# A change to a kernel

A Trainium2 kernel in raw Bass. Each change is traced through the code before it is run; then its result is given, and at the end why.

## The inputs

From the reference program:

~~~python
kernel_name = 'mk_macaron_d2_jaxref_r8_be6ae6'
~~~

The reference program's inputs, by name, type and shape:

~~~text
L0_attn_x: float32 [16, 512, 128]
L0_attn_WQ: float32 [128, 128]
L0_attn_WK: float32 [128, 128]
L0_attn_WV: float32 [128, 128]
L0_ffn_Wg: float32 [128, 8]
L0_ffn_bg: float32 [8]
L0_ffn_W1: float32 [8, 128, 512]
L0_ffn_b1: float32 [8, 512]
L0_ffn_W2: float32 [8, 512, 128]
L0_ffn_b2: float32 [8, 128]
L1_attn_W_in: float32 [512, 128]
L1_attn_conv_w1: float32 [256, 4]
L1_attn_conv_b1: float32 [256]
L1_attn_conv_w2: float32 [256, 4]
L1_attn_conv_b2: float32 [256]
L1_attn_conv_gates: float32 [2]
L1_attn_W_x: float32 [96, 256]
L1_attn_W_dt: float32 [256, 64]
L1_attn_b_dt: float32 [256]
L1_attn_A_log: float32 [256, 16]
L1_attn_D_param: float32 [256]
L1_attn_W_out: float32 [128, 256]
L1_ffn_gate_w: float32 [128, 8]
L1_ffn_w1: float32 [8, 128, 512]
L1_ffn_b1: float32 [8, 512]
L1_ffn_w2: float32 [8, 512, 128]
L1_ffn_b2: float32 [8, 128]
L1_ffn_gamma: float32 [128]
L1_ffn_beta: float32 [128]
~~~

## The kernel

This version passes the check below. Parts that the changes do not touch are left out, as marked.

~~~python
import concourse.bass as bass
from concourse import mybir
from contextlib import ExitStack
F32 = mybir.dt.float32
BF16 = mybir.dt.bfloat16
I32 = mybir.dt.int32
U32 = mybir.dt.uint32
ALU = mybir.AluOpType
ACT = mybir.ActivationFunctionType
AX = mybir.AxisListType
P = 128
BATCH, SEQ, D = 16, 512, 128
TOKENS = BATCH * SEQ
TILES = TOKENS // P
SEQ_TILES = SEQ // P
EXPERTS, TOPK, HIDDEN = 8, 2, 512
FT = HIDDEN // P
BLOCK = 256
BANK = 512
RING = 4
# ... lines 21 to 24 left out
ROW = D + 1 + TOPK
NOWHERE = TOPK * TOKENS
SPREAD = BLOCK // P
# ... lines 28 to 33 left out
PACK = HIDDEN + FT * D + FT
# ... lines 35 to 37 left out
INNER, STATES, RANK, TAPS = 256, 16, 64, 4
DT = INNER // P
PAD = 2 * (TAPS - 1)
class Chain:
    def __init__(self, eng, sem):
        self.eng, self.sem, self.n, self.base = eng, sem, 0, None
# ... lines 44 to 49 left out
    def link(self, ins):
        ins.then_inc(self.sem, 1)
# ... lines 52 to 54 left out
        self.eng.wait_ge(self.sem, at if self.base is None else self.base + at)
# ... lines 56 to 85 left out
class Stage:
    def __init__(self, nc, name):
        self.nc, self.name, self.ctx, self.sems = nc, name, ExitStack(), []
    def sem(self, n):
        self.sems.append(self.nc.alloc_semaphore(f"{self.name}_{n}"))
        return self.sems[-1]
# ... lines 92 to 107 left out
def sequences(eng, body, chain=None, links=0, steps=BATCH, tail=1):
    turns = (steps - 3 - tail) // 2
# ... lines 110 to 118 left out
    for s in range(steps - tail, steps):
        body(s, s % 2, s // 2, False, s == steps - 1)
class Norm:
    def __init__(self, st, k, name, double=False, tiles=SEQ_TILES, cut=None):
        self.k, self.w, self.cut = k, 2 if double else 1, cut or (lambda s: (s * tiles, tiles))
        self.asked, self.logged, self.rooted, self.begun = (st.sem(f"{name}_{n}") for n in ("asked", "logged", "rooted", "begun"))
        self.stats = st.sb(f"{name}_stats", [P, tiles, 6])
        self.scaled = st.sem(f"{name}_scaled")
# ... lines 127 to 130 left out
        t0, T = self.cut(s)
        st, m, o, v, w = self.stats[:, 0:T, :], self.mean[:, 0:T], self.odd[:, 0:T], self.var[:, 0:T], self.shifted[:, :, 0:T]
# ... lines 133 to 146 left out
        T = self.cut(s)[1]
# ... lines 148 to 152 left out
        T = self.cut(s)[1]
        root, newton, shifted, rstd = (v[:, :, 0:T] for v in (self.root, self.newton, self.shifted, self.rstd))
        dve.wait_ge(self.rooted, s + 1)
        yield from chain.link(nc.vector.scalar_tensor_tensor(out=newton, in0=root, scalar=-0.5, in1=root, op0=ALU.mult, op1=ALU.mult))
        yield from chain.link(nc.vector.tensor_tensor(newton, newton, shifted, ALU.mult))
        yield from chain.link(nc.vector.scalar_tensor_tensor(out=rstd, in0=newton, scalar=1.5, in1=root, op0=ALU.add, op1=ALU.mult))
    def dve_scales(self, nc, s):
        T = self.cut(s)[1]
        return nc.vector.scalar_tensor_tensor(out=self.shift[:, 0:T], in0=self.mean[:, 0:T], scalar=-1.0, in1=self.rstd[:, self.w - 1, 0:T], op0=ALU.mult, op1=ALU.mult)
    def act_apply(self, nc, act, out, s):
        t0, T = self.cut(s)
        act.wait_ge(self.scaled, s + 1)
        for j in range(T):
            last = nc.scalar.activation(out[:, j, 0:D], rows_of(self.k.X, t0 + j), ACT.Identity, bias=self.shift[:, j:j + 1], scale=self.rstd[:, self.w - 1, j:j + 1])
        return last
class Router:
    def __init__(self, st, k, first, psT, psL, psP, sizes=None):
        self.k, self.first, self.psT, self.psL, self.psP = k, first, psT, psL, psP
        self.sizes, self.whole = sizes, sizes is not None
        T = self.tiles = max(sizes) if sizes else SEQ_TILES
        places = [P, 1, TILES] if sizes else [P, 2, T]
        self.norm = Norm(st, k, "r", double=not first, tiles=T, cut=self.cut)
# ... lines 175 to 181 stand in the diff
        self.top, self.inv = st.sb("r_top", [P, T]), st.sb("r_inv", [P, T])
        self.pv = st.sb("r_pv", [P, 2, T])
        self.hot = st.sb("r_hot", [P, T, TOPK * EXPERTS])
        self.hot_bf = st.sb("r_hot_bf", [P, T, TOPK * EXPERTS], BF16)
        self.pos = st.sb("r_pos", [P, T, TOPK * EXPERTS])
        self.run = st.sb("r_run", [P, TOPK * EXPERTS])
        self.row = st.sb("r_row", [P, T, TOPK])
        self.idx = st.sb("r_idx", places + [TOPK], I32)
    def cut(self, s):
        return (sum(self.sizes[:s]), self.sizes[s]) if self.whole else (s * self.tiles, self.tiles)
    def rows(self, s, b):
        t0, T = self.cut(s)
        return self.xn[:, 0, t0:t0 + T, :] if self.whole else self.xn[:, b, :, :]
    def ids(self, s, b):
        t0, T = self.cut(s)
        return (self.idx[:, 0, t0:t0 + T, :] if self.whole else self.idx[:, b, :, :]).rearrange("p t c -> p (t c)")
    def copies(self, s):
        return TOPK * self.cut(s)[1]
    def free(self, eng, b, turn):
        if not self.whole and not (isinstance(turn, int) and turn == 0):
            eng.wait_ge(self.scattered[b], turn * (TOPK * self.tiles * 16))
    def dve_0(self, nc, dve, chain, s, b, turn):
        k, n = self.k, self.norm
        t0, T = self.cut(s)
# ... lines 206 to 215 left out
        t0, T = self.cut(s)
# ... lines 217 to 227 left out
    def pe_1b(self, nc, pe, s, b):
        psL = self.psL(b)
        pe.wait_ge(self.turned, s + 1)
# ... lines 231 to 233 left out
    def act_1(self, nc, act, s, b):
        n = self.cut(s)[1] * P
        act.wait_ge(self.flipped, s + 1)
        if self.first:
            nc.scalar.activation(self.xnT[:, 0:n], self.psT(b)[:, 0:n], ACT.Copy).then_inc(self.turned, 1)
        else:
            nc.scalar.activation(self.xnT[:, 0:n], self.psT(b)[:, 0:n], ACT.Identity, scale=self.k.gamma[:, :], bias=self.k.beta[:, :]).then_inc(self.turned, 1)
# ... lines 241 to 244 left out
    def dve_2a(self, nc, dve, chain, s, b):
        T = self.cut(s)[1]
# ... lines 247 to 252 left out
        nc.vector.tensor_tensor(L, src, self.wide(top, T), ALU.subtract).then_inc(self.centred, 1)
    def act_2(self, nc, act, s):
        T = self.cut(s)[1]
        act.wait_ge(self.centred, s + 1)
        nc.scalar.activation(self.prob[:, 0:T, :], self.L[:, 0:T, :], ACT.Exp).then_inc(self.exped, 1)
    def dve_2b(self, nc, dve, chain, s, b):
        T = self.cut(s)[1]
# ... lines 260 to 265 left out
            yield from chain.link(nc.vector.tensor_tensor(work, prob, self.wide(pv, T), ALU.is_equal))
            yield from chain.link(nc.vector.tensor_tensor(work, work, rank, ALU.mult))
            yield from chain.link(nc.vector.tensor_reduce(top, work, AX.X, ALU.max))
            yield from chain.link(nc.vector.tensor_tensor(h, work, self.wide(top, T), ALU.is_equal))
            if c == 0:
                yield from chain.link(nc.vector.scalar_tensor_tensor(out=prob, in0=h, scalar=-4.0, in1=prob, op0=ALU.mult, op1=ALU.add))
        nc.vector.tensor_tensor(self.hot_bf[:, 0:T, :], hot, self.all4(k.small[:, SIGN:SIGN + TOPK * EXPERTS], T), ALU.mult).then_inc(self.chosen, 1)
        yield from chain.link(nc.vector.tensor_tensor(inv, self.pv[:, 0, 0:T], self.pv[:, 1, 0:T], ALU.add))
        yield from chain.link(nc.vector.reciprocal(inv, inv))
        for c in range(TOPK):
            nc.vector.scalar_tensor_tensor(out=self.rows(s, b)[:, :, D + 1 + c], in0=self.pv[:, c, 0:T], scalar=0.5, in1=inv, op0=ALU.mult, op1=ALU.mult)
    def pe_2(self, nc, pe, s, b):
        psP, W, T = self.psP(b), TOPK * EXPERTS, self.cut(s)[1]
        pe.wait_ge(self.chosen, s + 1)
        for j in range(T + 1):
            for i in range(j):
                last = nc.tensor.matmul(psP[:, j * W:(j + 1) * W], self.k.ones[:, :], self.hot_bf[:, i, :], start=(i == 0), stop=(j == T and i == T - 1))
            if j < T:
                last = nc.tensor.matmul(psP[:, j * W:(j + 1) * W], self.k.before[:, :], self.hot_bf[:, j, :], start=(j == 0), stop=True)
        last.then_inc(self.placed, 1)
    def dve_2c(self, nc, dve, chain, s, b):
        k, W, T = self.k, TOPK * EXPERTS, self.cut(s)[1]
# ... lines 288 to 294 stand in the diff
    def dve_start(self, nc):
        return nc.vector.tensor_copy(self.run[:, :], self.k.small[:, BASE:BASE + TOPK * EXPERTS])
    def links(self):
        return (3, 2, 11 + 2, 3) if self.first else (3 + 1, 1, 11 + 2, 3)
    def pool_start(self, pool):
        self.last_row = pool.to_reg(DUMP - 1)
    def pool(self, pool, s, b):
        for i in range(self.copies(s)):
            self.pool_one(pool, s, b, i)
    def pool_one(self, pool, s, b, i):
        if i == 0:
            pool.wait_ge(self.rowed, s + 1)
            pool.sem_inc(self.taken, 1)
        pool.indirect_dma_start(out=self.k.xslots[:, :], out_offset=bass.IndirectOffsetOnAxis(ap=self.ids(s, b)[:, i:i + 1].bitcast(U32), axis=0),
                                in_=self.rows(s, b)[:, i // 2, :], in_offset=None, bounds_check=self.last_row, oob_is_err=False).then_inc(self.scattered[0 if self.whole else b], 16)
    def dve_tables(self, nc, dve, chain, st):
        k, E = self.k, EXPERTS
        names = "n1 start length nblk end before ones".split()
        n1, start, length, nblk, end, before, ones = (st.sb(f"r_{n}", [P, E]) for n in names)
        count_i = st.sb("r_count_i", [P, E], I32)
        owner, late = (st.sb(f"r_{n}", [P, NBLK, E]) for n in ("owner", "late"))
        of_block, row_f = st.sb("r_of_block", [P, NBLK]), st.sb("r_row_f", [P, NBLK])
# ... lines 317 to 322 left out
        chain(nc.vector.tensor_tensor(counts[:, :], self.run[:, :], k.small[:, BASE:BASE + TOPK * E], ALU.subtract))
# ... lines 324 to 333 left out
        nc.vector.tensor_copy(k.pad_row[:, :], nblk[:, :]).then_inc(self.tabled, 1)
# ... lines 335 to 339 left out
        chain(nc.vector.tensor_tensor(before[:, :], end[:, :], nblk[:, :], ALU.subtract))
        chain(nc.vector.tensor_tensor(owner[:, :, :], per_block(before[:, :]), numbers, ALU.is_le))
# ... lines 342 to 344 left out
        chain(nc.vector.tensor_scalar(before[:, :], before[:, :], float(-BLOCK), float(-DUMP), ALU.mult, ALU.add))
        chain(nc.vector.tensor_tensor(start[:, :], start[:, :], before[:, :], ALU.add))
# ... lines 347 to 364 left out
    def sp_pads(self, nc, sp, empty, cleared):
        sp.wait_ge(self.tabled, 1)
# ... lines 367 to 370 left out
        for r in at:
            sp.dma_start(self.k.xslots[bass.ds(r, BLOCK), :].rearrange("(p r) d -> p (r d)", p=P), empty).then_inc(self.zeroed, 16)
        if not self.first:
            self.sp_landed(sp)
        sp.wait_ge(self.zeroed, EXPERTS * 16)
# ... lines 376 to 380 left out
class Take:
    def __init__(self, st, k, source, tiles=SEQ_TILES, cut=None):
        self.k, self.source, self.cut = k, source, cut or (lambda s: (s * tiles, tiles))
        self.arrived = [st.sem(f"t_arrived{i}") for i in range(2)]
        self.taken, self.summed = st.sem("t_taken"), st.sem("t_summed")
        self.store = st.sb("t_rows", [P, 2, tiles, TOPK * D])
    def load(self, eng, s):
        t0, T = self.cut(s)
        if s >= 2:
            eng.wait_ge(self.taken, s - 1)
        rows = self.source[t0 * TOPK * P:(t0 + T) * TOPK * P, :].rearrange("(t p c) d -> p t (c d)", p=P, c=TOPK)
        eng.dma_start(self.store[:, s % 2, 0:T, :], rows).then_inc(self.arrived[s % 2], 16)
    def pe(self, nc, pe, s, b, turn, out):
        T = self.cut(s)[1]
        pe.wait_ge(self.arrived[b], turn * 16 + 16)
        if not (isinstance(s, int) and s == 0):
            pe.wait_ge(self.taken, s)
# ... lines 398 to 401 left out
    def dve_sum(self, nc, dve, s, total):
        t0, T = self.cut(s)
        x = self.k.X[:, bass.ds(t0, T), :]
        dve.wait_ge(self.summed, s + 1)
        nc.vector.tensor_tensor(x, x, total[:, 0:T * D].rearrange("p (a d) -> p a d", a=T), ALU.add).then_inc(self.taken, 1)
        dve.wait_ge(self.taken, s + 1)
    def dve(self, nc, dve, chain, s, b, turn):
        t0, T = self.cut(s)
# ... lines 410 to 413 left out
        dve.sem_inc(self.taken, 1)
STEPS = [SEQ_TILES, SEQ_TILES] + [2 * SEQ_TILES] * (TILES // SEQ_TILES // 2 - 1)
def route_stage(nc, k, name, source, first, x=None, here=(), blank=(), w=None):
    with Stage(nc, name) as st:
        st.sems.extend(here)
        psT, psL, psP = st.pb("psT", [P, 2 * SEQ_TILES * P]), st.pb("psL", [P, 2, BANK]), st.pb("psP", [P, BANK])
        R = Router(st, k, first, lambda b: psT[:, :], lambda b: psL[:, b % 2, :], lambda b: psP[:, :], STEPS)
        G = Take(st, k, source, max(STEPS), R.cut) if source is not None else None
        psG = st.pb("psG", [P, 2 * SEQ_TILES * D]) if G else None
        empty = st.sb("empty", [P, SPREAD * ROW])
        blanked, linked, cleared, loaded, gated, exped = map(st.sem, ("blanked", "linked", "cleared", "loaded", "gated", "exped"))
# ... lines 425 to 431 left out
        def _(dve):
# ... lines 433 to 435 left out
            clear_rows(nc, empty[:, :]).then_inc(cleared, 1)
            chain(R.dve_start(nc))
            def stats(s):
                if G:
                    G.dve_sum(nc, dve, s, psG)
# ... lines 441 to 454 left out
            if w:
# ... lines 456 to 459 left out
                for dt in range(DT):
# ... lines 461 to 488 left out
        def _(pe):
            if G:
                G.pe(nc, pe, 0, 0, 0, psG)
                G.pe(nc, pe, 1, 1, 0, psG)
            R.pe_1a(nc, pe, 0, 0)
            R.pe_1b(nc, pe, 0, 0)
            for s in range(last + 1):
                if s < last:
                    R.pe_1a(nc, pe, s + 1, s + 1)
                if G and s + 2 <= last:
                    G.pe(nc, pe, s + 2, s % 2, (s + 2) // 2, psG)
# ... lines 500 to 508 left out
        def _(sp):
# ... lines 510 to 521 left out
            if G:
                for s in range(last + 1):
                    G.load(sp, s)
            R.sp_pads(nc, sp, empty[:, :], cleared)
            if blank:
                sp.wait_ge(blanked, 16 * len(blank))
def end_stage(nc, k, source, out):
    with Stage(nc, "end") as st:
        G = Take(st, k, source)
        linked, added, saved = st.sem("linked"), st.sem("added"), st.sem("saved")
        block = st.block()
        @block.vector
        def _(dve):
            chain = Chain(dve, linked)
            def one(s, b, turn, first, last):
                straight(G.dve(nc, dve, chain, s, b, turn))
# ... lines 538 to 540 left out
        def _(sp):
            for s in range(BATCH):
                G.load(sp, s)
# ... lines 544 to 550 left out
    t0, T = sum(STEPS[:s]), STEPS[s]
    eng.dma_start(k.X[:, t0:t0 + T, :], x[t0 * P:(t0 + T) * P, :].rearrange("(t p) d -> p t d", p=P)).then_inc(here[s], 16)
def load_stage(nc, k, x, here, consts, l0_bg, gate_w, gamma, beta):
    with Stage(nc, "load") as st:
        loaded, zeroed, cleared = map(st.sem, ("loaded", "zeroed", "cleared"))
        empty = st.sb("empty", [P, SPREAD * ROW])
        token_i, slot_i = st.sb("token_i", [P, TILES], I32), st.sb("slot_i", [P, SPREAD], I32)
        raw = st.sb("raw", [P, 3 * P])
        counted = st.sem("counted")
        block = st.block()
        @block.gpsimd
        def _(pool):
            nc.gpsimd.iota(token_i[:, :], pattern=[[TOPK * P, TILES]], base=0, channel_multiplier=TOPK)
            nc.gpsimd.iota(slot_i[:, :], pattern=[[1, SPREAD]], base=0, channel_multiplier=SPREAD).then_inc(counted, 1)
# ... lines 565 to 575 left out
        def _(act):
            act.wait_ge(cleared, 1)
            act.dma_start(k.xslots[DUMP:DUMP + BLOCK, :].rearrange("(p r) d -> p (r d)", p=P), empty[:, :]).then_inc(zeroed, 16)
            act.wait_ge(zeroed, 16)
        @block.vector
        def _(dve):
            nc.vector.memset(k.ones[:, :], 1.0)
            clear_rows(nc, empty[:, :]).then_inc(cleared, 1)
            dve.wait_ge(counted, 1)
# ... lines 585 to 587 left out
            nc.vector.tensor_copy(k.before[:, :], raw[:, 0:P])
            nc.vector.tensor_copy(k.causal[:, :], raw[:, P:2 * P])
            nc.vector.tensor_copy(k.ident_bf[:, :], raw[:, 2 * P:3 * P])
def blocks_stage(nc, k, name, pack, down_bias, gelu, target, affine=False):
    with Stage(nc, name) as st:
        sem, sb, pb = st.sem, st.sb, st.pb
        w_ready = [sem(f"w_ready{i}") for i in range(RING)]
        x_ready = [sem(f"x_ready{i}") for i in range(RING)]
        stored = [sem(f"stored{i}") for i in range(RING)]
        x_flipped, xT_ready, h_summed, h_ready, y_summed, y_biased, y_ready, weighed, g_ready, sent = map(
            sem, ("x_flipped", "xT_ready", "h_summed", "h_ready", "y_summed", "y_biased", "y_ready", "weighed", "g_ready", "sent"))
        W = sb("W", [P, RING, PACK])
# ... lines 600 to 621 left out
        def _(sp):
            def load(j, q, waits):
# ... lines 624 to 631 left out
                sp.dma_start(W[:, q, :], pack[bass.ds(e, 1), :, :].rearrange("a p n -> (a p) n")).then_inc(w_ready[q], 16)
# ... lines 633 to 651 left out
        def _(pe):
# ... lines 653 to 657 left out
            def one(j, q, t):
# ... lines 659 to 661 left out
                for f in range(FT):
                    nc.tensor.matmul(psH[:, f, 0:BLOCK], W[:, q, f * P:(f + 1) * P], xT[:, b, :], start=True, stop=True).then_inc(h_summed, 1)
# ... lines 664 to 667 left out
                for f in range(FT):
                    pe.wait_ge(h_ready, j * FT + f + 1)
                    for s in range(SPREAD):
                        last = nc.tensor.matmul(psY[:, b, s * D:(s + 1) * D], H[:, b, f, s * P:(s + 1) * P], W[:, q, HIDDEN + f * D:HIDDEN + (f + 1) * D],
# ... lines 672 to 676 left out
        def _(act):
            with act.Fori(0, TURNS) as t:
                for q in range(RING):
                    b = q % 2
                    for f in range(FT):
                        act.wait_ge(h_summed, (t * RING + q) * FT + f + 1)
                        nc.scalar.activation(H[:, b, f, :], psH[:, f, 0:BLOCK], gelu, bias=W[:, q, HIDDEN + FT * D + f:HIDDEN + FT * D + f + 1]).then_inc(h_ready, 1)
# ... lines 684 to 715 left out
def attention_stage(nc, k, wqkv, source):
    with Stage(nc, "att") as st:
        sem, sb, pb = st.sem, st.sb, st.pb
        w_ready, linked, normed, flipped, turned, q_summed, k_summed, v_summed, qk_ready, v_ready = map(
            sem, ("w_ready", "linked", "normed", "flipped", "turned", "q_summed", "k_summed", "v_summed", "qk_ready", "v_ready"))
        scored, topped, exped, p_flipped, p_turned, summed, added, holed, cleared = map(
            sem, ("scored", "topped", "exped", "p_flipped", "p_turned", "summed", "added", "holed", "cleared"))
        W = sb("W", [P, 3, P])
# ... lines 724 to 729 left out
        empty = sb("empty", [P, SPREAD * ROW])
# ... lines 731 to 733 left out
        psR = pb("psR", [P, SEQ])
        G = Take(st, k, source)
        N = Norm(st, k, "n")
        R = Router(st, k, True, lambda b: psT[:, :], lambda b: psR[:, 0:4 * EXPERTS], lambda b: psR[:, 256:])
# ... lines 738 to 740 left out
        def _(sp):
            sp.dma_start(W[:, :, :], wqkv).then_inc(w_ready, 16)
            for s in range(BATCH):
                G.load(sp, s)
            R.sp_pads(nc, sp, empty[:, :], cleared)
# ... lines 746 to 757 left out
        def _(pe):
# ... lines 759 to 766 left out
            def project_qk(s):
                pe.wait_ge(turned, s + 1)
                if positive(s):
                    pe.wait_ge(v_ready, s)
                nc.tensor.matmul(psQ[:, :], W[:, 0, :], xnT[:, :], start=True, stop=True).then_inc(q_summed, 1)
                nc.tensor.matmul(psT[:, :], W[:, 1, :], xnT[:, :], start=True, stop=True).then_inc(k_summed, 1)
            def project_v(s):
                pe.wait_ge(qk_ready, s * 2 + 1)
                for j in range(ST):
                    ins = nc.tensor.matmul(psQ[:, j * P:(j + 1) * P], xnT[:, j * P:(j + 1) * P], W[:, 2, :], start=True, stop=True)
# ... lines 777 to 792 left out
            def weigh(s, b, i):
                t = s * ST + i
                pe.wait_ge(p_turned, t + 1)
                if i == 0:
                    pe.wait_ge(v_ready, s + 1)
# ... lines 798 to 802 left out
            def body(s, b, turn, first, last):
                for i in range(ST):
# ... lines 805 to 816 left out
                    if i == 0 and there(s, -2):
                        if there(s, 1):
                            pe.wait_ge(turned, s + 2)
                        R.pe_1a(nc, pe, s - 2, b)
                    if i == 1:
                        if there(s, -2):
                            if positive(s - 2):
                                pe.wait_ge(R.rowed, s - 2)
# ... lines 825 to 843 left out
            pe.wait_ge(R.rowed, s - 1)
# ... lines 845 to 849 left out
            pe.wait_ge(R.rowed, s)
# ... lines 851 to 853 left out
        def _(act):
# ... lines 855 to 857 left out
            def turn_rows(s):
                act.wait_ge(flipped, s + 1)
                nc.scalar.activation(xnT[:, :], psT[:, :], ACT.Copy).then_inc(turned, 1)
# ... lines 861 to 865 left out
            def project_v(s, b):
                act.wait_ge(v_summed, s + 1)
                nc.scalar.activation(V[:, b, :, :], psQ[:, :].rearrange("p (a d) -> p a d", a=4), ACT.Copy).then_inc(v_ready, 1)
# ... lines 869 to 926 left out
        def _(dve):
            chain = Chain(dve, linked)
            clear_rows(nc, empty[:, :]).then_inc(cleared, 1)
            chain(R.dve_start(nc))
            def stats(s, b, turn):
                yield from G.dve(nc, dve, chain, s, b, turn)
# ... lines 933 to 957 left out
            def body(s, b, turn, first, last):
                before, ahead, older = there(s, -1), there(s, 2), there(s, -2)
                weave(then(mask(s, 0), finish(s - 1, 2) if before else ()), stats(s + 2, b, turn + 1) if ahead else iter(()))
                straight(mask(s, 1))
                if before:
# ... lines 963 to 965 left out
                weave(then(mask(s, 2), finish(s, 0)), normalize(s + 2) if ahead else iter(()), R.dve_2b(nc, dve, chain, s - 2, b) if older else iter(()))
                weave(then(mask(s, 3), finish(s, 1), R.dve_2c(nc, dve, chain, s - 2, b) if older else ()),
                      R.dve_0(nc, dve, chain, s - 1, 1 - b, turn - 1 + b) if before else iter(()))
            sequences(dve, body, chain, 2 * (3 * ST + 2 + 4 + 3 + 4 + sum(R.links())), tail=3)
            s, b = BATCH - 1, 1
            straight(finish(s, 2), R.dve_2a(nc, dve, chain, s - 1, 0), finish(s, 3))
            weave(R.dve_2b(nc, dve, chain, s - 1, 0), renormalize(s))
            weave(R.dve_2c(nc, dve, chain, s - 1, 0), R.dve_0(nc, dve, chain, s, b, s // 2))
            straight(R.dve_2a(nc, dve, chain, s, b), R.dve_2b(nc, dve, chain, s, b), R.dve_2c(nc, dve, chain, s, b))
            R.dve_tables(nc, dve, chain, st)
def scan_stage(nc, k, source):
    with Stage(nc, "ssm") as st:
        sem, sb, pb = st.sem, st.sb, st.pb
        Win, Wtap, Wx, Wdt, Wout, col, A, diag, mixer = k.Win, k.Wtap, k.Wx, k.Wdt, k.Wout, k.col, k.A, k.diag, k.mixer
        xn = sb("xn", [P, 4, D])
        hT = sb("hT", [P, PAD + SEQ])
        pre = sb("pre", [P, 2 * DT, SEQ])
        absv, soft = pre[:, 0:DT, :], pre[:, DT:, :]
        zs, xc, delta = (sb(n, [P, 2, DT, SEQ]) for n in ("zs", "xc", "delta"))
        low = sb("low", [RANK + 2 * STATES, SEQ])
        v, rest = sb("v", [P, DT, SEQ]), sb("rest", [P, DT, SEQ])
# ... lines 987 to 993 stand in the diff
        empty = dA[:, 0, :, :].rearrange("p a t -> p (a t)")[:, 0:SPREAD * ROW]
        psA, psX, ux = pb("psA", [P, SEQ]), pb("psX", [P, DT, SEQ]), pb("ux", [P, DT, SEQ])
        psR, psY = pb("psR", [P, SEQ]), pb("psY", [P, DT, SEQ])
        bc_ready, rows_out = [sem(f"bc_ready{i}") for i in range(SLOTS)], sem("rows_out")
        G, N = Take(st, k, source), Norm(st, k, "n")
        R = Router(st, k, False, lambda b: psR[:, :], lambda b: psR[:, 0:4 * EXPERTS], lambda b: psR[:, 256:])
        linked, setup, normed, flipped, turned, fronted, emptied, z_fronted, z_done, silu_done, mixes, mixed = map(
            sem, "linked setup normed flipped turned fronted emptied z_fronted z_done silu_done mixes mixed".split())
        projected, low_ready, one_ready, dt_summed, v_half, v_ready, abs_ready, u_ready, l_ready, rest_ready, sized, delta_ready, ux_ready = map(
            sem, "projected low_ready one_ready dt_summed v_half v_ready abs_ready u_ready l_ready rest_ready sized delta_ready ux_ready".split())
        dA_ready, dBx_half, dBx_done, h_half, h_ready, hc_ready, y_summed, y_ready, out_summed, added, cleared = map(
            sem, "dA_ready dBx_half dBx_done h_half h_ready hc_ready y_summed y_ready out_summed added cleared".split())
        block = st.block()
        LAST = BATCH - 1
        there = lambda s: 0 <= s < BATCH
        fronts = [psX[:, 0, :], psX[:, 1, :], ux[:, 0, :], ux[:, 1, :]], [psY[:, 0, :], psY[:, 1, :]]
        def at_least(eng, signal, count):
            if count > 0:
                eng.wait_ge(signal, count)
        @block.sync
        def _(sp):
            def spread(s, b):
                sp.wait_ge(low_ready, s + 1)
                sp.dma_start(k.bc_rows[b], low[RANK:, :]).then_inc(rows_out, 16)
                sp.wait_ge(rows_out, s * 16 + 16)
                both = k.bc_rows[b].rearrange("(a k n) t -> a k n t", a=1, k=2)
                for c in range(CHUNKS):
                    if s > 0 or c >= SLOTS:
                        sp.wait_ge(hc_ready, s * NB + (c - SLOTS + 1) * CHUNK)
                    sp.dma_start(BC[:, c % SLOTS, :, :, :], both[:, :, c * CHUNK:(c + 1) * CHUNK, :].to_broadcast([P, 2, CHUNK, SEQ])).then_inc(bc_ready[c % SLOTS], 16)
                if s + 3 < BATCH:
                    G.load(sp, s + 3)
            for s in range(3):
                G.load(sp, s)
            for s in range(BATCH):
                spread(s, s % 2)
            R.sp_pads(nc, sp, empty, cleared)
# ... lines 1031 to 1040 stand in the diff
                at_least(pe, v_ready, s)
                for j in range(ST):
                    last = nc.tensor.transpose(psA[:, j * P:(j + 1) * P], xn[:, j, :], k.ident[:, :])
# ... lines 1044 to 1052 stand in the diff
                last.then_inc(fronted, 1)
            def conv_z(s, dt, out):
                if s > 0:
                    pe.wait_ge(emptied if dt == 0 else z_done, s * 4 + 4 if dt == 0 else s * DT + 1)
                nc.tensor.matmul(out, Win[:, INNER + dt * P:INNER + (dt + 1) * P], hT[:, PAD:PAD + SEQ], start=True, stop=True).then_inc(z_fronted, 1)
            def mix(s):
                pe.wait_ge(silu_done, s + 1)
                pe.wait_ge(z_done, s * DT + DT)
                for dt, out in enumerate((psA, psR)):
# ... lines 1062 to 1068 stand in the diff
                pe.wait_ge(mixed, s * DT + DT)
                for dt in range(DT):
                    last = nc.tensor.matmul(psA[0:RANK + 2 * STATES, :], Wx[:, dt, :], xc[:, b, dt, :], start=(dt == 0), stop=(dt == DT - 1))
                last.then_inc(projected, 1)
            def steps(s, dt):
                if dt == 0:
                    pe.wait_ge(low_ready, s + 1)
                else:
                    pe.wait_ge(v_half, s + 1)
                nc.tensor.matmul(psA[:, :], Wdt[:, dt * P:(dt + 1) * P], low[0:RANK, :], start=True, stop=True).then_inc(dt_summed, 1)
            def out(s):
                pe.wait_ge(y_ready, s + 1)
                pe.wait_ge(G.taken, min(s + 4, BATCH))
                for j in range(ST):
                    for dt in range(DT):
                        last = nc.tensor.matmul(psR[:, j * P:(j + 1) * P], v[:, dt, j * P:(j + 1) * P], Wout[:, dt, :], start=(dt == 0), stop=(dt == DT - 1))
                last.then_inc(out_summed, 1)
            def total(s, b, n):
                pe.wait_ge(hc_ready, s * NB + n + 1)
                if n == 0:
                    at_least(pe, y_ready, s)
                if n == SKIP:
                    for dt in range(DT):
                        nc.tensor.matmul(psY[:, dt, :], diag[:, dt, :], xc[:, b, dt, :], start=False, stop=False)
                for dt in range(DT):
                    last = nc.tensor.matmul(psY[:, dt, :], k.ident[:, :], HC[:, n % RP, dt, :], start=(n == 0), stop=(n == NB - 1))
                last.then_inc(y_summed, 1)
            def logits(s):
                pe.wait_ge(added, s + 1)
                pe.wait_ge(mixed, min(s + 3, BATCH) * DT)
                at_least(pe, R.rowed, s)
                R.pe_1a(nc, pe, s, s % 2)
            def places(s):
                pe.wait_ge(added, min(s + 2, LAST))
                R.pe_2(nc, pe, s, s % 2)
            pe.wait_ge(setup, 1)
            gather(0)
            flip(0)
            gather(1)
            for g in range(4):
                conv(0, g, fronts[0][g])
            for dt in range(DT):
                conv_z(0, dt, fronts[1][dt])
            mix(0)
            project(0, 0)
# ... lines 1114 to 1119 stand in the diff
                for n in range(NB):
                    if n == 0 and before:
                        total(s - 1, 1 - b, NB - 2)
                        total(s - 1, 1 - b, NB - 1)
                    if n >= 2:
# ... lines 1125 to 1152 stand in the diff
            pe.wait_ge(R.rowed, LAST)
            out(LAST)
            logits(LAST)
            R.pe_1b(nc, pe, LAST, 1)
            R.pe_2(nc, pe, LAST, 1)
        @block.scalar
        def _(act):
            def to_hT(s):
                act.wait_ge(flipped, s + 1)
# ... lines 1162 to 1167 stand in the diff
                act.wait_ge(z_fronted, s * DT + 1)
                at_least(act, y_ready, s - 1)
                nc.scalar.activation(zs[:, b, 0, :], front[0], ACT.Silu).then_inc(z_done, 1)
                act.wait_ge(emptied, s * 4 + 4)
                nc.scalar.activation(pre[:, :, :], pre[:, :, :], ACT.Silu).then_inc(silu_done, 1)
                act.wait_ge(z_fronted, s * DT + 2)
                nc.scalar.activation(zs[:, b, 1, :], front[1], ACT.Silu).then_inc(z_done, 1)
                act.preload_act_table_set("natural_log_exp_and_others")
            def to_xc(s, b):
                for dt, front in enumerate((psA, psR)):
                    act.wait_ge(mixes, s * DT + dt + 1)
                    nc.scalar.activation(xc[:, b, dt, :], front[:, :], ACT.Copy).then_inc(mixed, 1)
            def to_low(s):
                act.wait_ge(projected, s + 1)
                at_least(act, rows_out, s * 16)
                nc.scalar.activation(low[:, :], psA[0:RANK + 2 * STATES, :], ACT.Copy).then_inc(low_ready, 1)
            def soften(s):
                for dt in range(DT):
                    act.wait_ge(dt_summed, s * DT + dt + 1)
                    nc.scalar.activation(absv[:, dt, :], psA[:, :], ACT.Abs, bias=col[:, dt, 2:3]).then_inc(abs_ready, 1)
                    nc.scalar.activation(v[:, dt, :], psA[:, :], ACT.Relu, bias=col[:, dt, 2:3]).then_inc(v_half if dt == 0 else v_ready, 1)
                act.wait_ge(abs_ready, s * DT + DT)
# ... lines 1190 to 1196 stand in the diff
                if n == 0:
                    act.wait_ge(delta_ready, s + 1)
                at_least(act, h_ready, s * NB + n - RA + 1)
                for dt in range(DT):
                    last = nc.scalar.activation(dA[:, n % RA, dt, 1:], delta[:, b, dt, 1:], ACT.Exp, scale=A[:, dt, n:n + 1])
                last.then_inc(dA_ready, 1)
            def normal(s):
                N.act_apply(nc, act, xn, s).then_inc(normed, 1)
            act.preload_act_table_set("natural_log_exp_and_others")
            act.wait_ge(setup, 1)
            N.act_root(nc, act, 0)
            normal(0)
            to_hT(0)
            for g in range(4):
                empty(0, g, fronts[0][g])
            silu(0, 0, fronts[1])
            to_xc(0, 0)
            to_low(0)
# ... lines 1215 to 1221 stand in the diff
                b = s % 2
                before, after, later = there(s - 1), there(s + 1), there(s + 2)
                for n in range(NB):
                    if n + 2 < NB:
# ... lines 1226 to 1255 stand in the diff
            R.act_2(nc, act, LAST)
        @block.gpsimd
        def _(pool):
            R.pool_start(pool)
            for s in range(BATCH):
                for n in range(NB):
                    pool.wait_ge(h_ready, s * NB + n + 1)
                    if s < LAST or n + 1 < NB:
                        pool.wait_ge(dBx_done, s * NB + n + 2)
                    at_least(pool, y_summed, s * NB + n - RP + 1)
                    nc.gpsimd.tensor_tensor(HC[:, n % RP, :, :], H[:, n % RH, :, :], BC[:, n // CHUNK % SLOTS, 1, n % CHUNK:n % CHUNK + 1, :].to_broadcast([P, DT, SEQ]), ALU.mult).then_inc(hc_ready, 1)
                    if n >= 8 and there(s - 2):
                        R.pool_one(pool, s - 2, s % 2, n - 8)
            R.pool(pool, LAST - 1, 0)
            R.pool(pool, LAST, 1)
        @block.vector
        def _(dve):
            chain = Chain(dve, linked)
            small = Between()
            def take(s):
                G.dve_sum(nc, dve, s, psR)
            def normalize(s):
# ... lines 1278 to 1282 left out
            def lengthen(s):
                dve.wait_ge(l_ready, s + 1)
                dve.wait_ge(rest_ready, s + 1)
                nc.vector.tensor_tensor(rest[:, :, :], absv, rest[:, :, :], ALU.add).then_inc(sized, 1)
            def weigh(s, b):
                dve.wait_ge(sized, s + 1)
                dve.wait_ge(v_ready, s + 1)
                nc.vector.tensor_tensor(delta[:, b, :, :], rest[:, :, :], v[:, :, :], ALU.add).then_inc(delta_ready, 1)
                dve.wait_ge(delta_ready, s + 1)
                at_least(dve, dBx_done, s * NB)
                nc.vector.tensor_tensor(ux[:, :, :], delta[:, b, :, :], xc[:, b, :, :], ALU.mult).then_inc(ux_ready, 1)
            def gated(s, b):
                dve.wait_ge(y_summed, s * NB + NB)
                dve.wait_ge(z_done, s * DT + DT)
                nc.vector.tensor_tensor(v[:, :, :], psY[:, :, :], zs[:, b, :, :], ALU.mult).then_inc(y_ready, 1)
            def add(s):
                dve.wait_ge(out_summed, s + 1)
                four = k.X[:, bass.ds(s * ST, ST), :]
                nc.vector.tensor_tensor(four, four, psR[:, :].rearrange("p (a d) -> p a d", a=ST), ALU.add).then_inc(added, 1)
                dve.wait_ge(added, s + 1)
            def state(s, n):
# ... lines 1304 to 1309 left out
                at_least(dve, h_half, m)
                nc.vector.tensor_tensor(psX[:, 0, :], ux[:, 0, :], BC[:, c % SLOTS, 0, n % CHUNK, :], ALU.mult).then_inc(dBx_half, 1)
                small.step()
                at_least(dve, h_ready, m)
# ... lines 1314 to 1317 left out
                at_least(dve, hc_ready, m - RH + 1)
# ... lines 1319 to 1331 left out
            lengthen(0)
            weigh(0, 0)
            for s in range(BATCH):
                b = s % 2
                before, after, later, older = there(s - 1), there(s + 1), there(s + 2), there(s - 2)
                for n in range(NB):
                    state(s, n)
                    if n == 1 and before:
                        gated(s - 1, 1 - b)
                    if n == 2 and later:
                        take(s + 2)
                        small.begin(N.dve_stats(nc, chain, s + 2))
                    if n == 3 and before:
                        add(s - 1)
                        small.begin(R.norm.dve_stats(nc, chain, s - 1))
                    if n == 5 and later:
# ... lines 1348 to 1350 left out
                    if n == 6 and before:
                        small.begin(R.dve_0(nc, dve, chain, s - 1, 1 - b, (s - 1) // 2))
                    if n == 12 and before:
                        small.begin(R.dve_2a(nc, dve, chain, s - 1, 1 - b))
                    if n == 13 and after:
                        correct(s + 1)
                    if n == 14 and after:
                        lengthen(s + 1)
                    if n == 13 and before:
                        small.begin(R.dve_2b(nc, dve, chain, s - 1, 1 - b))
                    if n == 15 and after:
                        weigh(s + 1, 1 - b)
            small.finish()
            gated(LAST, 1)
            straight(R.dve_2c(nc, dve, chain, LAST - 1, 0))
            add(LAST)
            clear_rows(nc, empty).then_inc(cleared, 1)
            straight(R.norm.dve_stats(nc, chain, LAST))
            straight(R.dve_0(nc, dve, chain, LAST, 1, LAST // 2))
            straight(R.dve_2a(nc, dve, chain, LAST, 1))
            straight(R.dve_2b(nc, dve, chain, LAST, 1))
            straight(R.dve_2c(nc, dve, chain, LAST, 1))
            R.dve_tables(nc, dve, chain, st)
def macaron_kernel(nc, x, consts, l0_pack, l1_pack, l0_b2, l1_b2, wqkv, l0_bg, l0_wg, l1_wg, gamma, beta, w_in, taps, w_x, w_dt, w_out, col, conv_gates, out):
    k = Core()
    with ExitStack() as ctx:
# ... lines 1377 to 1380 left out
        k.before = sb("before", [P, P], BF16)
# ... lines 1382 to 1392 left out
        k.Win, k.Wtap, k.diag = sb("Win", [P, 2 * INNER]), sb("Wtap", [P, 2, TAPS, INNER]), sb("diag", [P, DT, P])
        k.mixer = sb("mixer", [P, 2, P])
        k.Wx, k.Wdt, k.Wout = sb("Wx", [P, DT, RANK + 2 * STATES]), sb("Wdt", [RANK, INNER]), sb("Wout", [P, DT, D])
        k.col, k.gates, k.A = sb("col", [P, DT, 4 + STATES]), sb("gates", [P, 2]), sb("A", [P, DT, STATES])
# ... lines 1397 to 1411 left out
def kernel(**inputs):
    import numpy as np
    import concourse.bacc as bacc
    from concourse.bass_utils import run_bass_kernel_spmd as run
# ... lines 1416 to 1430 left out
    two = lambda v: v.reshape(DT, P, -1).transpose(1, 0, 2)
# ... lines 1432 to 1455 left out
    return run(nc, [given], core_ids=[0]).results[0]["out"].reshape(BATCH, SEQ, D)
~~~

## The check

Each version is built for the chip and then run in the instruction-level simulator with its race detector on. The run must end, and the outputs must be finite and agree with the reference within bounds. A version can fail by a data race, a semaphore race, a deadlock, NaN or inf, wrong values, a read of memory that it has not written, or a refusal by the build. The simulator fills memory that was never written with NaN and refuses most reads of bytes that still belong to an earlier tile.

## Change 1, to the kernel above

~~~diff
--- before.py
+++ after.py
@@ -175,7 +175,7 @@
         self.normed, self.flipped, self.turned, self.scored, self.centred = map(st.sem, ("r_normed", "r_flipped", "r_turned", "r_scored", "r_centred"))
         self.exped, self.chosen, self.placed, self.rowed, self.taken = map(st.sem, ("r_exped", "r_chosen", "r_placed", "r_rowed", "r_taken"))
         self.scattered = [st.sem(f"r_scattered{i}") for i in range(1 if self.whole else 2)]
-        self.zeroed, self.tabled = st.sem("r_zeroed"), st.sem("r_tabled")
+        self.zeroed, self.tabled, self.counted = st.sem("r_zeroed"), st.sem("r_tabled"), st.sem("r_counted")
         self.xn = st.sb("r_xn", places + [ROW])
         self.xnT = st.sb("r_xnT", [P, T * P])
         self.L, self.prob, self.work = (st.sb(f"r_{n}", [P, T, EXPERTS]) for n in ("L", "prob", "work"))
@@ -288,7 +288,7 @@
         psP, pos, row = self.psP(b), self.pos[:, 0:T, :], self.row[:, 0:T, :]
         dve.wait_ge(self.placed, s + 1)
         yield from chain.link(nc.vector.tensor_tensor(pos, psP[:, 0:T * W].rearrange("p (t c) -> p t c", t=T), self.all4(self.run[:, :], T), ALU.add))
-        nc.vector.tensor_tensor(self.run[:, :], psP[:, T * W:(T + 1) * W], self.run[:, :], ALU.add)
+        nc.vector.tensor_tensor(self.run[:, :], psP[:, T * W:(T + 1) * W], self.run[:, :], ALU.add).then_inc(self.counted, 1)
         yield from chain.link(nc.vector.tensor_tensor(pos, pos, self.hot[:, 0:T, :], ALU.mult))
         yield from chain.link(nc.vector.tensor_reduce(row, pos.rearrange("p t (c e) -> p t c e", c=TOPK), AX.X, ALU.add))
         nc.vector.tensor_copy(self.ids(s, b), row.rearrange("p t c -> p (t c)")).then_inc(self.rowed, 1)
@@ -987,7 +987,7 @@
         RA, RH, RP = 4, 4, 4
         dA, H, HC = (sb(n, [P, r, DT, SEQ]) for n, r in (("dA", RA), ("H", RH), ("HC", RP)))
         ST, NB = SEQ_TILES, STATES
-        SKIP = 9
+        SKIP = 10
         CHUNK, SLOTS = 2, 4
         CHUNKS = STATES // CHUNK
         BC = sb("BC", [P, SLOTS, 2, CHUNK, SEQ])
@@ -1031,10 +1031,10 @@
         @block.tensor
         def _(pe):
             def gather(s):
-                at_least(pe, R.centred, s - 3)
-                at_least(pe, mixed, (s - 1) * DT)
                 if s == 1:
                     pe.wait_ge(G.taken, 1)
+                if s >= 2:
+                    pe.wait_ge(emptied, min(s, LAST) * 4 + 2)
                 G.pe(nc, pe, s, s % 2, s // 2, psR)
             def flip(s):
                 pe.wait_ge(normed, s + 1)
@@ -1044,9 +1044,14 @@
                 last.then_inc(flipped, 1)
             def conv(s, g, out):
                 c, dt = g // DT, g % DT
-                pe.wait_ge(turned, s + 1)
-                if s > 0:
-                    at_least(pe, v_ready if g == 0 else emptied, s if g == 0 else s * 4 + g)
+                if g == 0:
+                    pe.wait_ge(turned, s + 1)
+                if g == 1 and s > 0:
+                    pe.wait_ge(mixed, s * DT)
+                    pe.wait_ge(G.taken, s + 1)
+                    at_least(pe, R.centred, s - 2)
+                if g >= 2 and s > 0:
+                    pe.wait_ge(emptied, s * 4 + g if g == 3 else s * 4 + 1)
                 for t in range(TAPS):
                     back = (TAPS - 1 - t) * (c + 1)
                     last = nc.tensor.matmul(out, Wtap[:, c, t, dt * P:(dt + 1) * P], hT[:, PAD - back:PAD - back + SEQ], start=(t == 0), stop=(t == TAPS - 1))
@@ -1062,7 +1067,7 @@
                     if dt == 1:
                         pe.wait_ge(G.taken, min(s + 2, BATCH))
                         at_least(pe, added, s - 1)
-                        at_least(pe, R.rowed, s - 2)
+                        at_least(pe, R.counted, s - 2)
                     nc.tensor.matmul(out[:, :], mixer[:, 0, :], pre[:, dt, :], start=True, stop=False)
                     nc.tensor.matmul(out[:, :], mixer[:, 1, :], pre[:, DT + dt, :], start=False, stop=True).then_inc(mixes, 1)
             def project(s, b):
@@ -1114,6 +1119,8 @@
             steps(0, 0)
             steps(0, 1)
             flip(1)
+            conv(1, 0, psA[:, :])
+            conv(1, 1, psR[:, :])
             for s in range(BATCH):
                 b = s % 2
                 before, after, later, older = there(s - 1), there(s + 1), there(s + 2), there(s - 2)
@@ -1125,28 +1132,34 @@
                         total(s, b, n - 2)
                     if n == 0 and later:
                         gather(s + 2)
+                    if n == 1 and after:
+                        conv(s + 1, 2, psA[:, :])
                     if n == 2 and before:
                         out(s - 1)
-                    if 1 <= n <= 4 and after:
-                        conv(s + 1, n - 1, psA[:, :])
+                    if n == 3 and after:
+                        conv(s + 1, 3, psA[:, :])
                     if n == 5 and older:
                         places(s - 2)
-                    if n in (5, 6) and after:
-                        conv_z(s + 1, n - 5, psA[:, :])
+                    if n in (4, 5) and after:
+                        conv_z(s + 1, n - 4, psA[:, :])
+                    if n == 7 and after:
+                        mix(s + 1)
                     if n == 8 and after:
-                        mix(s + 1)
+                        project(s + 1, 1 - b)
                     if n == 9 and after:
-                        project(s + 1, 1 - b)
+                        steps(s + 1, 0)
                     if n == 10 and before:
                         logits(s - 1)
                     if n == 10 and after:
-                        steps(s + 1, 0)
-                    if n == 11 and after:
                         steps(s + 1, 1)
-                    if n == 12 and before:
+                    if n == 11 and before:
                         R.pe_1b(nc, pe, s - 1, 1 - b)
                     if n == 12 and later:
                         flip(s + 2)
+                    if n == 14 and later:
+                        conv(s + 2, 0, psA[:, :])
+                    if n == 15 and later:
+                        conv(s + 2, 1, psR[:, :])
             total(LAST, 1, NB - 2)
             total(LAST, 1, NB - 1)
             places(LAST - 1)
@@ -1162,6 +1175,7 @@
                 nc.scalar.activation(hT[:, PAD:], psA[:, :], ACT.Copy).then_inc(turned, 1)
             def empty(s, g, front):
                 act.wait_ge(fronted, s * 4 + g + 1)
+                at_least(act, sized, s)
                 nc.scalar.activation(pre[:, g, :], front, ACT.Identity, bias=col[:, g % DT, g // DT:g // DT + 1]).then_inc(emptied, 1)
             def silu(s, b, front):
                 act.preload_act_table_set("silu_and_others")
@@ -1190,7 +1204,9 @@
                 nc.scalar.activation(soft, absv, ACT.Exp, scale=-1.0).then_inc(u_ready, 1)
                 act.wait_ge(u_ready, s + 1)
                 nc.scalar.activation(rest[:, :, :], soft, ACT.Identity, bias=1.0).then_inc(one_ready, 1)
+            def lengthen(s):
                 act.preload_act_table_set("natural_log")
+                act.wait_ge(u_ready, s + 1)
                 nc.scalar.activation(absv, soft, ACT.Ln, bias=1.0).then_inc(l_ready, 1)
                 act.preload_act_table_set("natural_log_exp_and_others")
             def decay(s, b, n):
@@ -1215,7 +1231,10 @@
             N.act_root(nc, act, 1)
             normal(1)
             soften(0)
+            lengthen(0)
             to_hT(1)
+            empty(1, 0, psA[:, :])
+            empty(1, 1, psR[:, :])
             decay(0, 0, 0)
             decay(0, 0, 1)
             for s in range(BATCH):
@@ -1226,30 +1245,34 @@
                         decay(s, b, n + 2)
                     elif after:
                         decay(s + 1, 1 - b, n + 2 - NB)
-                    if 2 <= n <= 5 and after:
-                        empty(s + 1, n - 2, psA[:, :])
+                    if n in (2, 4) and after:
+                        empty(s + 1, 1 + n // 2, psA[:, :])
                     if n == 5 and later:
                         N.act_root(nc, act, s + 2)
+                    if n == 5 and after:
+                        silu(s + 1, 1 - b, (psA[:, :], psA[:, :]))
                     if n == 6 and before:
                         R.norm.act_root(nc, act, s - 1)
-                    if n == 6 and after:
-                        silu(s + 1, 1 - b, (psA[:, :], psA[:, :]))
+                    if n == 7 and after:
+                        to_xc(s + 1, 1 - b)
                     if n == 8 and after:
-                        to_xc(s + 1, 1 - b)
-                    if n == 9 and after:
                         to_low(s + 1)
                     if n == 9 and before:
                         R.act_0(nc, act, s - 1, 1 - b, (s - 1) // 2)
+                    if n == 10 and after:
+                        soften(s + 1)
                     if n == 10 and before:
                         R.act_1(nc, act, s - 1, 1 - b)
-                    if n == 10 and later:
+                    if n == 11 and later:
                         normal(s + 2)
-                    if n == 11 and after:
-                        soften(s + 1)
+                    if n == 12 and after:
+                        lengthen(s + 1)
                     if n == 13 and before:
                         R.act_2(nc, act, s - 1)
                     if n == 13 and later:
                         to_hT(s + 2)
+                        empty(s + 2, 0, psA[:, :])
+                        empty(s + 2, 1, psR[:, :])
             R.norm.act_root(nc, act, LAST)
             R.act_0(nc, act, LAST, 1, LAST // 2)
             R.act_1(nc, act, LAST, 1)
~~~

### Trace

1. Hunks in order.
   - Router: allocates a semaphore `counted`.
   - `dve_2c`: the `self.run` add now increments `counted`.
   - `SKIP` goes from 9 to 10, which moves the `diag` matmuls into `psY`.
   - `gather`: the `centred` and `mixed` waits go; for s >= 2 a wait on `emptied` comes. It writes `psR`.
   - `conv`: the waits are split by g, over `turned`, `mixed`, `G.taken`, `R.centred` and `emptied`.
   - `mix`: dt 1 waits for `R.counted` instead of `R.rowed`. It writes `psR`.
   - PE prologue: adds `conv(1, 0, psA)` and `conv(1, 1, psR)`.
   - PE loop: convs, `conv_z`, `mix`, `project`, `steps` and `pe_1b` move; `conv(s + 2, 0)` and `conv(s + 2, 1)` end the trip.
   - `empty`: adds a wait on `sized`. It writes `pre`.
   - ACT: the Ln part of `soften` becomes `lengthen`.
   - ACT prologue and loop are moved to match.

2. `counted` and `mix`. The run add reads `psP` columns T*W to (T+1)*W, after the `pos` add that reads columns 0 to T*W. Both run on VectorE, and the second carries the increment. `mix(s)` at dt 1 asks for s - 2, so both reads of sequence s - 3 must have been issued. VectorE is described as strict FIFO, and the `pos` add carries its own chain increment. Each sequence adds one to `counted`, so the count s - 2 stands for sequences 0 to s - 3, the same range as the old `rowed` wait. The counts agree.

3. `SKIP = 10`. With NB = 16, `total(s, b, 10)` is called at PE n = 12. The `diag` matmuls use start=False, stop=False inside the group opened at n = 0 and closed at n = 15. `xc[:, b]` was ready a trip earlier. This closes.

4. Prologue convs, with s = 1. `conv(1, 0, psA)` waits `turned` >= 2. `to_hT(1)` reads `psA` and carries that increment, and on the ACT queue it follows `soften(0)`, the earlier `psA` reader. `conv(1, 1, psR)` waits `mixed` >= 2, so `to_xc(0, 0)` has read `psR`, and `G.taken` >= 2, so `dve_sum` for sequence 1 has read `psR`. `at_least(pe, R.centred, -1)` does nothing. Both bank reuses are ordered.

5. ACT prologue. `empty(1, 0, psA)` waits `fronted` >= 5, which `conv(1, 0)` supplies, and `sized` >= 1. That comes from VectorE `lengthen(0)`, which needs `l_ready` (from the ACT `lengthen(0)`, issued earlier) and `rest_ready`, whose producer lies in lines left out. Nothing printed makes it depend on sequence 2. After this prologue the increments on `emptied` are four from `empty(0, 0..3)` and two from `empty(1, 0)` and `empty(1, 1)`: 6 in total.

6. `gather`, first trip of the loop. At s = 0, n = 0, `later = there(2)` is true, so the PE calls `gather(2)`. The new line is `pe.wait_ge(emptied, min(s, LAST) * 4 + 2)`, with the parameter s equal to 2: it waits for `emptied` >= 10. Is 10 the right number on this semaphore's scale? Sequence q raises it from 4q to 4q + 4, as `silu` confirms with `emptied, s * 4 + 4` and `conv` g = 3 with `s * 4 + g`. The value 10 therefore means that `empty(2, 1)` has completed. The semaphore stands at 6 at most.

7. Can anything raise it from 6 to 10 while the PE waits? The next increment is `empty(1, 2, psA)`, at ACT n = 2 of trip 0. It waits `fronted` >= 1 * 4 + 2 + 1 = 7. `fronted` is incremented by `conv` only: four in sequence 0, then two for `conv(1, 0)` and `conv(1, 1)`, giving 6. The seventh comes from `conv(1, 2, psA)`, which the PE issues at n = 1, after `gather(2)`. The sequencer holds a queued instruction behind its semaphore, and the Trainium skill lets only LDWEIGHTS be pulled ahead on this engine while MATMULs stay in program order. So `conv(1, 2)` cannot run first.

8. The longer cycle says the same. `empty(2, 1)` sits at ACT n = 13 after `to_hT(2)`, which waits `flipped` >= 3 from `flip(2)`. That waits `normed` >= 3, from `normal(2)`, whose statistics start after `take(2)` on VectorE. `take(2)` is `dve_sum`, waiting `summed` >= 3, which comes from `gather(2)` itself. Could the argument be an earlier sequence? The call is `gather(s + 2)`, and `G.pe(nc, pe, s, s % 2, s // 2, psR)` uses the same parameter as the sequence. The first two calls, `gather(0)` and `gather(1)`, skip the new wait. Middle trip: s = 7 would call `gather(9)` and ask for 38 while at most 4 * 8 + 2 = 34 could have come. Last trip with `later`: s = 13, `gather(15)`, 62 against 58. Every trip asks one sequence too many.

9. Remaining places, briefly. `conv(s + 2, 1, psR)` at n = 15 asks for `mixed` of s + 1, `taken` of s + 2 and `centred` of s - 1. The matching `to_xc`, `take` and `dve_2a` were issued at slots 7, 2 and 12, so these have suppliers in order. ACT `empty` with g = 2 waits `sized`, which is already met. `counted` is one small semaphore, and no new buffer is made, so no space or operand question arises. These schedules are never reached on the device.

10. Weighing. The accesses before the block, in the prologue, are ordered by `turned`, `mixed` and `G.taken`. The wait in `gather(2)` for 10 against a reachable 6 is certain on every schedule: PE stops at n = 0 of trip 0, ACT stops at `empty(1, 2)`, and VectorE stops at `take(2)` at the latest. The forecast is a deadlock.

Verdict before the run: it deadlocks (chance of passing: 2 in 100).

### Result

The version deadlocked.

~~~text
DeadlockException: Deadlock detected!
simulate(): machine quiescent with 7 timeline(s) still parked — deadlock:
  Core 0: PE waits for ACT, ACT waits for PE.
  The program has branches, so an instruction said to be still to come may never run.
  Core 0: PE is stuck at I-10712 (EventSemaphore, just before kernel.py:400): ssm_emptied (Sem140) is 6 and must be >= 10. ACT I-12998 (Activation, kernel.py:1179) would add 1, but comes 1 instruction after I-12997, where ACT is stuck; 57 more instructions would add to it.
  Core 0: ACT is stuck at I-12997 (EventSemaphore, just before kernel.py:1179): ssm_fronted (Sem139) is 6 and must be >= 7. PE I-10719 (Matmult, kernel.py:1057) would add 1, but comes 6 instructions after I-10712, where PE is stuck; 57 more instructions would add to it.
  Core 0: SP is stuck at I-10211 (DMACopy, kernel.py:1023): ssm_hc_ready (Sem164) is 2 and must be >= 4. PL I-14839 (TensorTensor, kernel.py:1289) would add 1, but PL is stuck at it; 253 more instructions would add to it.
  Core 0: DVE is stuck at I-16112 (TensorTensor, kernel.py:406): ssm_t_summed (Sem108) is 2 and must be >= 3. PE I-10714 (Matmult, kernel.py:400) would add 1, but comes 2 instructions after I-10712, where PE is stuck; 13 more instructions would add to it.
  Core 0: PL is stuck at I-14839 (TensorTensor, kernel.py:1289): ssm_dBx_done (Sem161) is 3 and must be >= 4. DVE I-16126 (TensorTensor, kernel.py:1337) would add 1, but comes 10 instructions after I-16112, where DVE is stuck; 252 more instructions would add to it.
~~~

## Trying a fix

Step 6 found it: PE holds at `emptied` 6 of 10 because `min(s, LAST) * 4 + 2` counts the gathered sequence; ACT's `fronted` 6 of 7 is step 7's other half. The wait must name the previous sequence, whose `empty(s - 1, 1)` frees `psR`.

~~~diff
--- before.py
+++ after.py
@@ -1035,5 +1035,5 @@
                     pe.wait_ge(G.taken, 1)
                 if s >= 2:
-                    pe.wait_ge(emptied, min(s, LAST) * 4 + 2)
+                    pe.wait_ge(emptied, (s - 1) * 4 + 2)
                 G.pe(nc, pe, s, s % 2, s // 2, psR)
             def flip(s):
~~~

`gather(2)` now asks for 6, which `empty(1, 1)` supplies in the prologue; later gathers ask for what ACT issues at n = 13 of the preceding trip. That read of `psR` is the one before the gather, and `conv` g = 1 already waited for the older readers. No count or buffer is added. The remaining risk is a second fault in the moved schedule, never yet run past trip 0, or in the left-out VectorE slots; it weighs little. Chance of passing: 86 in 100.

The patched version passed the check.

The run confirms that the threshold was the fault and that no second one shows under the check; the patched version was not run on a chip. The patch cures the fault: `gather` still waits for the read of `psR` that precedes it, and nothing of the change is given up. Dropping `min(s, LAST)` loses nothing, since `gather` is called with at most `LAST`.

## Why change 1 failed

The deciding rule is in the code: a wait cannot need an increment that only follows it in the same chain of waits. The Trainium skill's page on hangs names unsatisfiable semaphore waits as a cause, so a chip would hang too (not run).

Before the change the loop's convs wrote `psA`, and `gather` was held by `centred` and `mixed`, which cover the logits and the mix in `psR`.

The trace in hindsight. The forecast of a deadlock was right. Steps 6 and 7 decided it, and the message prints the same pair of waits. Step 10's stopping points also match: ACT at `empty(1, 2)` and VectorE at the sum in `take(2)`.

Step 5 rested on the left-out producer of `rest_ready`. The message settles that doubt for the prologue, since PE and ACT both got past it. Steps 2, 3 and 9 concern places beyond the hang; the patched version keeps those lines and passed, which settles them for the check only. Step 2 also leans on the left-out slot of `dve_2c`.

To carry over. When a change puts a new semaphore wait on any engine's queue, convert the threshold into the exact increment it needs, and check that this increment's producer does not itself need, directly or through other engines, something the same queue issues afterwards.
